# A change to a kernel

A Trainium2 kernel in Tile for eight cores. Each change is traced through the code before it is run; then its result is given, and at the end why.

## The inputs

From the reference program:

~~~python
kernel_name = 'mk_decoder_postln_d1_seqx_r4_c0ace6'
~~~

The reference program's inputs, by name, type and shape, before any split over the cores:

~~~text
x: bfloat16 [4, 512, 256]
ctx_512: bfloat16 [4, 1024, 128]
L0_attn_Wq: bfloat16 [256, 1024]
L0_attn_Wk: bfloat16 [256, 1024]
L0_attn_Wv: bfloat16 [256, 1024]
L0_attn_Wo: bfloat16 [1024, 256]
L0_attn_bo: bfloat16 [256]
L0_xattn_Wk: bfloat16 [256, 256]
L0_xattn_bk: bfloat16 [256]
L0_xattn_Wq: bfloat16 [256, 256]
L0_xattn_bq: bfloat16 [256]
L0_xattn_Wv: bfloat16 [256, 256]
L0_xattn_bv: bfloat16 [256]
L0_xattn_Wck: bfloat16 [128, 256]
L0_xattn_bck: bfloat16 [256]
L0_xattn_Wcq: bfloat16 [256, 256]
L0_xattn_bcq: bfloat16 [256]
L0_xattn_Wcv: bfloat16 [128, 256]
L0_xattn_bcv: bfloat16 [256]
L0_xattn_Wp: bfloat16 [256, 256]
L0_xattn_bp: bfloat16 [256]
L0_ffn_w1: bfloat16 [1024, 256]
L0_ffn_conv_w: bfloat16 [1024, 1, 3]
L0_ffn_conv_b: bfloat16 [1024]
L0_ffn_w2: bfloat16 [256, 1024]
~~~

## The kernel

This version passes the check below. Parts that the changes do not touch are left out, as marked.

~~~python
import ml_dtypes
import numpy as np
import concourse.bass as bass
import concourse.tile as tile
from concourse import mybir
from concourse.libnrt import (
    PhysicalAddress,
    get_dma_mask_from_physical,
    logical_to_physical_core_id,
)
BF = mybir.dt.bfloat16
F16 = mybir.dt.float16
F32 = mybir.dt.float32
ALU = mybir.AluOpType
ACTF = mybir.ActivationFunctionType
AX = mybir.AxisListType
PE, DVE, POOL, SP, ACT = (
    mybir.EngineType.PE,
    mybir.EngineType.DVE,
    mybir.EngineType.Pool,
    mybir.EngineType.SP,
    mybir.EngineType.Activation,
)
NARM = 512
MAGIC = 1536.0
def input_shard_spec():
    return {}
# ... lines 28 to 50 left out
def kernel(tc, ins, outs):
    nc = tc.nc
    out = outs[0]
    G = [list(range(8))]
# ... lines 55 to 64 left out
    ):
        def t_(shape, dt, name):
            return big.tile(shape, dt, name=name)
# ... lines 68 to 70 left out
        def load_xk(a):
            for s in range(2):
                src = xv[bass.ds(b_sp, 1), bass.ds(p_sp if s == 0 else 1 - p_sp, 1), a]
                nc.sync.dma_start(out=xk[a][64 * s : 64 * s + 64], in_=src.squeeze(0).squeeze(0))
        cst = t_([128, 264], BF, "cst")
        nc.scalar.dma_start(out=cst[:], in_=ctab[:, :])
        def wload(eng, pid, name, key):
            w = t_([128, 2, 512], BF, name)
            eng.dma_start(
# ... lines 80 to 85 left out
        wq = wload(nc.scalar, pid_ac, "wq", "L0_attn_Wq")
# ... lines 87 to 112 left out
        bias = t_([128, 6, 2], BF, "bias")
# ... lines 114 to 120 left out
        nc.sync.dma_start(out=wcv[:], in_=ins["L0_xattn_Wcv"][:, :])
        def wload2(eng, name, key):
            w = t_([128, 2, 256], BF, name)
            eng.dma_start(out=w[:], in_=ins[key][:, :].rearrange("(k p) n -> p k n", p=128))
            return w
# ... lines 126 to 129 left out
        wp = wload2(nc.sync, "wp", "L0_xattn_Wp")
# ... lines 131 to 143 left out
        W = t_([128, 257, 2], BF, "W")
        wall = t_([128, 8, 1024], BF, "wall")
        wsr = t_([128, 8, 2], F32, "wsr")
        Gt = [t_([128, 8, 256], BF, f"G{t}") for t in range(2)]
        PF = [t_([128, 8, 128], BF, f"PF{i}") for i in range(4)]
        PD = [t_([128, 16, 128], BF, f"PD{i}") for i in range(2)]
# ... lines 150 to 153 left out
        V = [t_([128, 8, 65], BF, f"V{k}") for k in range(4)]
# ... lines 155 to 159 left out
        mhalf = t_([128, 2], F32, "mhalf")
# ... lines 161 to 177 left out
        ident16 = t_([128, 128], F16, "ident16")
# ... lines 179 to 191 left out
        ):
# ... lines 193 to 197 left out
            def send(parts_fn):
                for arm in tc.SwitchCoreId([POOL], n=NARM):
                    r = arm.logical % 8
                    pnc, rid, mask = _peer(arm, r ^ 1)
                    for o, i, sem in parts_fn(r):
                        cc.remote_dma(o, i, remote_sem=sem, pid=pnc, routing_id=rid, dma_engine_mask=mask)
            def psS(name="S"):
                return ps.tile([128, 2, 512], F32, name=name, tag="S")
            def psO(shape, name="O"):
                return ps.tile(shape, F32, name=name, tag="O", bufs=2)
            def psT(shape, dt, name="T"):
                return ps.tile(shape, dt, name=name, tag="T", bufs=2)
            def vcopy(o, i):
                nc.vector.tensor_copy(out=o, in_=i)
            def scopy(o, i):
                nc.scalar.copy(out=o, in_=i)
            def warm(n):
                st = psT([128, 512], F32, "warm")
                for i in range(n):
                    nc.tensor.matmul(st[:], wz[:, 0:128], wz[:], start=True, stop=True)
            bgq = []
            def bg(n):
                for g in list(bgq):
                    if n <= 0:
                        return
                    try:
                        cost = next(g)
                    except StopIteration:
                        bgq.remove(g)
                        continue
                    n -= 1 if cost is None else cost
            def drain():
                while bgq:
                    bg(99)
            def run(g):
                for _ in g:
                    pass
            pend = []
            now = [0]
            def step(score, kind, scale, pvs, n_bg, mask=None):
                st = psS()
                score(st)
                if kind == "F":
                    P = nextP("F")
                    nc.scalar.activation(
                        out=P[:].rearrange("p a b -> p (a b)"),
                        in_=st[:].rearrange("p a b -> p (a b)"),
                        func=ACTF.Exp,
                        scale=scale,
                    )
                else:
                    P = nextP("D")
                    nc.scalar.activation(
                        out=P[:, :, 64:128],
                        in_=st[:].rearrange("p a (h c) -> p (a h) c", h=8),
                        func=ACTF.Exp,
                        scale=scale,
                    )
                bg(n_bg)
                flush(now[0])
                lag = 1
                if mask is not None:
                    def apply(P):
                        if kind == "F":
                            v = P[:, :, 0:64]
                            m = mask.rearrange("p (o c) -> p o c", o=1).to_broadcast([128, 8, 64])
                        else:
                            v = P[:, :, 64:128].rearrange("p (a s h) c -> p a s h c", a=2, s=2)
                            m = mask
                        if kind == "F":
                            nc.vector.tensor_tensor(out=v, in0=v, in1=m, op=ALU.mult)
                        else:
                            for a in range(2):
                                nc.vector.tensor_tensor(out=v[:, a], in0=v[:, a], in1=m, op=ALU.mult)
                    pend.append((now[0] + 1, apply, P))
                    lag = 2
                pend.extend([(now[0] + lag, f, P) for f in pvs])
                now[0] += 1
                return P
            def flush(upto=1 << 30):
                todo = [e for e in pend if e[0] <= upto]
                pend[:] = [e for e in pend if e[0] > upto]
                for _, f, P in sorted(todo, key=lambda e: e[0]):
                    f(P)
            KT = [t_([128, 4, 256], BF, f"KT{a}") for a in range(2)]
            QT = [t_([128, 4, 2, 2, 64], BF, f"QT{a}") for a in range(2)]
            xT = [t_([128, 2, 256], BF, f"xT{a}") for a in range(2)]
            def make_xT(a):
# ... lines 286 to 291 left out
                vcopy(xT[a][:], tp[:])
            def proj_bank(a, w, dst, bank, ce, st):
                for j in range(2):
                    hp = 2 * bank + j
# ... lines 296 to 299 left out
                ce(dst[:, 2 * bank : 2 * bank + 2], st[:])
            def qflat(a):
                return QT[a][:].rearrange("p h k s i -> p h (k s i)")
            def projv(kb, ce):
                a, k = kb // 2, kb % 2
                st = psT([128, 512], F32, "projv")
                for kt in range(2):
                    nc.tensor.matmul(
                        st[:], xT[a][:, kt, k * 128 : k * 128 + 128], wv[:, kt], start=kt == 0, stop=kt == 1
                    )
                ce(V[kb][:, :, 0:64], st[:].rearrange("p (h d) -> p h d", h=8))
            Rall = t_([128, 96], F32, "Rall")
            def mask4(m, n):
                return m.rearrange("p (s o) c -> p s o c", o=1).to_broadcast([128, n, 4, 64])
            def l1_score(s, kb, t):
                def score(st):
                    for hp in range(4):
                        for h in range(2):
                            nc.tensor.matmul(
                                st[:, h, hp * 128 : hp * 128 + 128],
                                KT[kb // 2][64 * h : 64 * h + 64, hp, (kb % 2) * 128 : (kb % 2) * 128 + 128],
                                QT[t][64 * h : 64 * h + 64, hp, :, s, :],
                                start=hp == 0,
                                stop=hp == 3,
                            )
                return score
            def l1_diag_score(t):
                def score(st):
                    for hp in range(4):
                        for h in range(2):
                            nc.tensor.matmul(
                                st[:, h].rearrange("p (s x c) -> p s x c", s=2, x=4)[:, :, hp, :],
                                KT[t][64 * h : 64 * h + 64, hp, 128:256],
                                QT[t][64 * h : 64 * h + 64, hp, 1, :, :],
                                start=hp == 0,
                                stop=hp == 3,
                            )
                return score
            Oc = {}
            def l1_pv(P, key, kb, s, first, last):
                if first:
                    Oc[key] = [psO([128, 4, 65]) for _ in range(2)]
                O = Oc[key]
                for j in range(8):
                    seg = (j % 2) * 4 + j // 2 if s is None else (j % 2) * 8 + s * 4 + j // 2
                    nc.tensor.matmul(
                        O[j // 4][:, j % 4, :],
                        P[:, seg, :],
                        V[kb][:, j, :],
                        start=first and j % 4 == 0,
                        stop=last and j % 4 == 3,
                    )
            def l1_norm(key):
                s, t = key
                O = Oc[key]
                On = work.tile([128, 8, 64], BF, name="On")
                for q in range(2):
                    c0 = (t * 2 + s) * 8 + 4 * q
                    r = Rall[:, c0 : c0 + 4].rearrange("p (h o) -> p h o", o=1)
                    nc.vector.reciprocal(out=r, in_=O[q][:, :, 64:65])
                    nc.vector.tensor_tensor(
                        out=On[:, 4 * q : 4 * q + 4],
                        in0=O[q][:, :, 0:64],
                        in1=r.to_broadcast([128, 4, 64]),
                        op=ALU.mult,
                    )
                return On
            xb = t_([128, 2, 256], F32, "xb")
            xbr = t_([128, 2, 256], F32, "xbr")
            x1p = [t_([128, 256], F32, f"x1p{t}") for t in range(2)]
            x1To = [t_([128, 2, 128], BF, f"x1To{t}") for t in range(2)]
            qzc = [[t_([128, 8, 128], BF, f"qzc{t}{g}") for g in range(2)] for t in range(2)]
# ... lines 372 to 374 left out
            def ln_stats(z, name):
                st6 = work.tile([128, 6], F32, name=f"st{name}")
                mv = work.tile([128, 2], F32, name=f"mv{name}")
                rs = work.tile([128, 1], F32, name=f"rs{name}")
                nc.vector.bn_stats(out=st6[:], in_=z)
                nc.vector.bn_aggr(out=mv[:], in_=st6[:])
                nc.vector.tensor_scalar(out=rs[:], in0=mv[:, 1:2], scalar1=1e-5, scalar2=None, op0=ALU.add)
                nc.gpsimd.tensor_tensor(out=rs[:], in0=rs[:], in1=mhalf[:, 0:1], op=ALU.pow)
                return mv, rs
            def ln_apply(o, z, mv, rs):
                nc.vector.tensor_scalar(
                    out=o, in0=z, scalar1=mv[:, 0:1], scalar2=rs[:], op0=ALU.subtract, op1=ALU.mult
                )
            def transpose2(src):
                tp = psT([128, 2, 128], BF)
                for kt in range(2):
                    nc.tensor.transpose(tp[:, kt], src[:, kt * 128 : kt * 128 + 128], ident)
                return tp
            def g_qproj(wt, bi, t, qz):
                st = psT([128, 2, 128], F32, "q")
                qs = work.tile([128, 2, 128], BF, name="qs")
                for g in range(2):
                    for kt in range(2):
                        nc.tensor.matmul(
                            st[:, g], wt[:, kt, g * 128 : g * 128 + 128], x1To[t][:, kt], start=kt == 0, stop=kt == 1
                        )
                for g in range(2):
                    nc.vector.tensor_scalar(
                        out=qs[:, g], in0=st[:, g], scalar1=bias[:, bi, g : g + 1], scalar2=None, op0=ALU.add
                    )
                for g in range(2):
                    for q in range(2):
                        nc.vector.tensor_tensor(
                            out=qz[g][:, 4 * q : 4 * q + 4],
                            in0=qs[:, g : g + 1].to_broadcast([128, 4, 128]),
                            in1=hmB[:, 4 * q : 4 * q + 4],
                            op=ALU.mult,
                        )
                    yield
            def g_l1(key, On):
                s, t = key
                yield 0
                tp = psT([128, 4, 128], BF)
                for hp in range(4):
                    nc.tensor.transpose(tp[:, hp], On[:, 2 * hp : 2 * hp + 2].rearrange("p a b -> p (a b)"), ident)
                OT = work.tile([128, 4, 128], BF, name="OT")
                vcopy(OT[:], tp[:])
                yield
                acc = psT([128, 256], F32, "acc")
                for hp in range(4):
                    nc.tensor.matmul(acc[:], OT[:, hp], wo[:, hp], start=hp == 0, stop=hp == 3)
                if s == 1:
                    snd = work.tile([128, 256], BF, name="snd")
                    vcopy(snd[:], acc[:])
                    send(lambda r: [(rcv1[t][:], snd[:], s_rcv1[t])])
                    cc.wait_inc(s_rcv1[t], 16, acquire=[rcv1[t][:]])
                    nc.gpsimd.tensor_tensor(out=xbr[:, t], in0=xb[:, t], in1=rcv1[t][:], op=ALU.add)
                    return
                nc.vector.tensor_tensor(out=zz[t][:], in0=acc[:], in1=xbr[:, t], op=ALU.add)
                mv, rs = ln_stats(zz[t][:], "1")
                yield
                yield 0
                x1b = work.tile([128, 256], BF, name="x1b")
                ln_apply(x1b[:], zz[t][:], mv, rs)
                tp = transpose2(x1b)
                vcopy(x1To[t][:], tp[:])
                send(lambda r: [(x1Tp[t][:], x1To[t][:], s_x1[t])])
                cc.wait_inc(s_x1[t], 16, acquire=[x1Tp[t][:]])
                yield
                yield from g_qproj(wcq, 0, t, qzc[t])
                x1 = work.tile([128, 256], F32, name="x1")
                ln_apply(x1[:], zz[t][:], mv, rs)
                if t == 0:
                    yield
                    yield from g_bpv()
                nc.gpsimd.tensor_tensor(out=x1p[t][:], in0=x1[:], in1=bpv[:], op=ALU.add)
            ctxT = [t_([128, 512], BF, f"ctxT{i}") for i in range(2)]
            KcT = [[t_([128, 512], BF, f"KcT{g}{i}") for i in range(2)] for g in range(2)]
            def ctx_half(i, ce=vcopy):
                tp = psT([128, 512], BF)
                for k in range(4):
                    nc.tensor.transpose(tp[:, k * 128 : k * 128 + 128], ctx_sb[:, 4 * i + k], ident)
                ce(ctxT[i][:], tp[:])
            def ctx_k(g, i, act=False):
                st = psT([128, 512], F32, "kc")
                nc.tensor.matmul(st[:], wck[:, g * 128 : g * 128 + 128], ctxT[i][:], start=True, stop=True)
                if act:
                    nc.scalar.activation(out=KcT[g][i][:], in_=st[:], func=ACTF.Identity, bias=bias[:, 2, g : g + 1])
                else:
                    nc.vector.tensor_scalar(
                        out=KcT[g][i][:], in0=st[:], scalar1=bias[:, 2, g : g + 1], scalar2=None, op0=ALU.add
                    )
            def ctx_v(k2, ce=vcopy):
                st = psT([128, 2, 256], F32, "vc")
                for i in range(2):
                    kb = 2 * k2 + i
                    nc.tensor.matmul(
                        st[:, i], ctxT[kb // 4][:, (kb % 4) * 128 : (kb % 4) * 128 + 128], wcv[:], start=True, stop=True
                    )
                ce(Vc[k2][:, :, :, 0:16], st[:].rearrange("p a (h d) -> p a h d", h=16))
            def g_ctx(i):
                ctx_half(i)
                yield
                ctx_k(0, i)
                yield
                ctx_k(1, i)
                yield
                ctx_v(2 * i)
                yield
                ctx_v(2 * i + 1)
                yield
            def g_one(*fs):
                for f in fs:
                    f()
                    yield
            bpv = t_([128, 256], F32, "bpv")
            def g_bpv():
                bvs = t_([128, 2], BF, "bvs")
                nc.gpsimd.tensor_tensor(out=bvs[:], in0=bias[:, 4], in1=bias[:, 5], op=ALU.add)
                bvb = t_([128, 2, 128], BF, "bvb")
                nc.gpsimd.tensor_copy(
                    out=bvb[:], in_=bvs[:].rearrange("p (g o) -> p g o", o=1).to_broadcast([128, 2, 128])
                )
                yield
                st = psT([128, 256], F32, "bpv")
                for kt in range(2):
                    nc.tensor.matmul(st[:], bvb[:, kt], wp[:, kt], start=kt == 0, stop=kt == 1)
                nc.vector.tensor_tensor(out=bpv[:], in0=st[:], in1=bpb[:], op=ALU.add)
                yield
            warm(11)
            make_xT(0)
            for bank in range(2):
                pt = psT if bank == 0 else lambda sh, dt, nm: psO(sh, nm)
                proj_bank(0, wk, KT[0][:], bank, scopy, pt([128, 2, 256], F32, "pk"))
                proj_bank(0, wq, qflat(0), bank, vcopy, pt([128, 2, 256], F32, "pq"))
            make_xT(1)
            for t in range(2):
                nc.gpsimd.tensor_tensor(out=xb[:, t], in0=xo[:, t], in1=bob[:], op=ALU.add)
            def pb(w, dst, bank, ce):
                return lambda: proj_bank(1, w, dst, bank, ce, psT([128, 2, 256], F32, "proj"))
            def finish(key):
                bgq.insert(0, g_l1(key, l1_norm(key)))
            bgq.append(g_one(lambda: projv(0, vcopy), lambda: projv(1, vcopy)))
            bgq.append(g_one(pb(wq, qflat(1), 0, vcopy), pb(wq, qflat(1), 1, vcopy)))
            mf = [msk[:, s_] for s_ in range(2)]
            md = mask4(msk[:], 2)
            m2 = msk[:, 0:1, :].to_broadcast([128, 8, 64]).rearrange("p (s h) c -> p s h c", s=2)
            step(l1_score(1, 0, 0), "F", 0.125, [lambda P: l1_pv(P, (1, 0), 0, None, True, False)], 2, mf[1])
            def d0(P):
                l1_pv(P, (1, 0), 1, 1, False, True)
                finish((1, 0))
            PD0 = step(l1_diag_score(0), "D", 0.125, [d0], 2, md)
            def f0(P):
                l1_pv(P, (0, 0), 0, None, True, False)
                l1_pv(PD0, (0, 0), 1, 0, False, True)
                finish((0, 0))
            step(l1_score(0, 0, 0), "F", 0.125, [f0], 2, mf[0])
            bgq.append(
                g_one(
                    pb(wk, KT[1][:], 0, scopy),
                    pb(wk, KT[1][:], 1, scopy),
                )
            )
            bgq.append(g_one(lambda: projv(2, vcopy), lambda: projv(3, vcopy)))
            bgq.append(g_ctx(0))
            def pv_t1(s, kb, first):
                def f(P):
                    l1_pv(P, (s, 1), kb, None, first, False)
                return f
            for kb in range(3):
                step(l1_score(1, kb, 1), "F", 0.125, [pv_t1(1, kb, kb == 0)], 2, mf[1] if kb == 2 else None)
            def d1(P):
                l1_pv(P, (1, 1), 3, 1, False, True)
                finish((1, 1))
            PD1 = step(l1_diag_score(1), "D", 0.125, [d1], 2, md)
            step(l1_score(0, 2, 1), "F", 0.125, [pv_t1(0, 2, True)], 2, mf[0])
            step(l1_score(0, 0, 1), "F", 0.125, [pv_t1(0, 0, False)], 2)
            def f1(P):
                l1_pv(P, (0, 1), 1, None, False, False)
                l1_pv(PD1, (0, 1), 3, 0, False, True)
                finish((0, 1))
            step(l1_score(0, 1, 1), "F", 0.125, [f1], 2)
            y = [t_([128, 16, 16], F32, f"y{t}") for t in range(2)]
            yb = [t_([128, 16, 16], BF, f"yb{t}") for t in range(2)]
            def l2_norm(O, t, base, first):
                c0 = base + 16 * t
                r = Rall[:, c0 : c0 + 16].rearrange("p (h o) -> p h o", o=1)
                nc.vector.reciprocal(out=r, in_=O[:, :, 16:17])
                rb = r.to_broadcast([128, 16, 16])
                if first:
                    nc.vector.tensor_tensor(out=y[t][:], in0=O[:, :, 0:16], in1=rb, op=ALU.mult)
                else:
                    tmp = work.tile([128, 16, 16], F32, name="ytmp")
                    nc.vector.tensor_tensor(out=tmp[:], in0=O[:, :, 0:16], in1=rb, op=ALU.mult)
                    nc.vector.tensor_tensor(out=yb[t][:], in0=y[t][:], in1=tmp[:], op=ALU.add)
            def l2_score(kmat, qz):
                def score(st):
                    for bank in range(2):
                        nc.tensor.matmul(st[:, bank], kmat, qz[:, 4 * bank : 4 * bank + 4, :], start=True, stop=True)
                return score
            def l2_pv(P, key, vmat, h0, n, first, last):
                if first:
                    Oc[key] = psO([128, 16, 17])
                O = Oc[key]
                for j in range(n):
                    nc.tensor.matmul(
                        O[:, h0 + j, :], P[:, j, :], vmat[:, h0 + j, :], start=first and j == 0, stop=last and j == n - 1
                    )
            def cross_step(t, kb, g, n_bg):
                def f(P):
                    l2_pv(P, ("c", t), Vc[kb // 2][:, kb % 2], 8 * g, 8, kb == 0 and g == 0, kb == 7 and g == 1)
                    if kb == 7 and g == 1:
                        l2_norm(Oc[("c", t)], t, 32, True)
                step(
                    l2_score(KcT[g][kb // 4][:, (kb % 4) * 128 : (kb % 4) * 128 + 128], qzc[t][g]),
                    "F",
                    0.25,
                    [f],
                    n_bg,
                )
            x1k = [t_([128, 2, 2, 2, 64], BF, f"x1k{t}") for t in range(2)]
            K2T = [[t_([128, 256], BF, f"K2T{g}{t}") for t in range(2)] for g in range(2)]
            def g_kv2(t):
# ... lines 598 to 624 left out
                yield
            def self_step(t, kb, g, n_bg, first, last):
                def f(P):
                    l2_pv(P, ("s", t), V2[kb // 2][:, kb % 2], 8 * g, 8, first, last)
                    if last:
                        l2_norm(Oc[("s", t)], t, 64, False)
                step(
                    l2_score(K2T[g][kb // 2][:, (kb % 2) * 128 : (kb % 2) * 128 + 128], qzs[t][g]),
                    "F",
                    0.25,
                    [f],
                    n_bg,
                    msk[:, 0] if kb == 2 * t else None,
                )
            def self_diag_step(t, n_bg, last):
                def score(st):
                    for g in range(2):
                        nc.tensor.matmul(
                            st[:, g], K2T[g][t][:, 128:256], qzs[t][g][:, :, 64:128], start=True, stop=True
                        )
                def f(P):
                    l2_pv(P, ("s", t), V2[t][:, 1], 0, 16, False, last)
                    if last:
                        l2_norm(Oc[("s", t)], t, 64, False)
                step(score, "D", 0.25, [f], n_bg, m2)
# ... lines 650 to 664 left out
            def g_ffn_weights():
# ... lines 666 to 680 left out
                for i in range(2):
                    neg = work.tile([128, 256], BF, name="neg")
# ... lines 683 to 701 left out
                yield
                tp = psT([128, 8, 128], BF)
                for kt in range(2):
                    for j in range(3):
                        nc.tensor.transpose(tp[:, kt * 3 + j], wtap[:, j, kt * 128 : kt * 128 + 128], ident)
                for dt_ in range(2):
                    nc.tensor.transpose(tp[:, 6 + dt_], wqi[1][:, dt_ * 128 : dt_ * 128 + 128], ident)
                vcopy(wmine[:], tp[:].rearrange("p a b -> p (a b)"))
                inc = cc.remote_dma_broadcast_einops(wall[:], wmine[:], remote_sem=s_wall, repeat="R p f -> S p R f")
                cc.wait_inc(s_wall, inc, acquire=[wall[:]])
                yield
            x2 = [t_([128, 256], F32, f"x2{t}") for t in range(2)]
            xqT = [t_([128, 128, 2], BF, f"xqT{t}") for t in range(2)]
            def g_l2_out(t):
                tp = transpose2(yb[t][:].rearrange("p h d -> p (h d)"))
                yT = work.tile([128, 2, 128], BF, name="yT")
                vcopy(yT[:], tp[:])
                yield
                acc = psT([128, 256], F32, "accp")
                for kt in range(2):
                    nc.tensor.matmul(acc[:], yT[:, kt], wp[:, kt], start=kt == 0, stop=kt == 1)
                z = work.tile([128, 256], F32, name="z2")
                nc.vector.tensor_tensor(out=z[:], in0=acc[:], in1=x1p[t][:], op=ALU.add)
                mv, rs = ln_stats(z[:], "2")
                zc = work.tile([128, 256], F32, name="zc")
                nc.vector.tensor_scalar(out=zc[:], in0=z[:], scalar1=mv[:, 0:1], scalar2=None, op0=ALU.subtract)
                am = work.tile([128, 5], F32, name="am")
                nc.vector.tensor_reduce(
                    out=am[:, 0:1], in_=zc[:], axis=AX.X, op=ALU.max, apply_absolute_value=True
                )
                yield
                yield 0
                nc.vector.tensor_scalar(
                    out=am[:, 1:2], in0=am[:, 0:1], scalar1=rs[:], scalar2=1e-5, op0=ALU.mult, op1=ALU.max
                )
                nc.vector.reciprocal(out=am[:, 2:3], in_=am[:, 1:2])
                nc.vector.tensor_scalar(
                    out=am[:, 3:4], in0=am[:, 2:3], scalar1=rs[:], scalar2=127.0, op0=ALU.mult, op1=ALU.mult
                )
                nc.vector.tensor_scalar(
                    out=am[:, 4:5],
                    in0=am[:, 1:2],
                    scalar1=wmean[:, 0:1],
                    scalar2=1.0 / 127,
                    op0=ALU.mult,
                    op1=ALU.mult,
                )
                xr = work.tile([128, 256], F16, name="xr")
                xq = work.tile([128, 256], BF, name="xq")
                nc.vector.tensor_scalar(
                    out=xr[:], in0=zc[:], scalar1=am[:, 3:4], scalar2=MAGIC, op0=ALU.mult, op1=ALU.add
                )
                nc.vector.tensor_scalar(
                    out=xq[:], in0=xr[:], scalar1=MAGIC, scalar2=am[:, 4:5], op0=ALU.subtract, op1=ALU.mult
                )
                yield
                tp = transpose2(xq)
                vcopy(xqT[t][:], tp[:].rearrange("p k c -> p c k"))
                def wparts(r):
                    o = (1 if r % 2 else 0) + 128 * t
                    return [(W[:, o : o + 128, :], xqT[t][:], s_w[t])]
                send(wparts)
                cc.wait_inc(s_w[t], 16, acquire=[W[:]])
                nc.vector.tensor_scalar(out=x2[t][:], in0=zc[:], scalar1=rs[:], scalar2=None, op0=ALU.mult)
                yield
            drain()
            bgq.append(g_ctx(1))
            for kb in range(8):
                for g in range(2):
                    cross_step(0, kb, g, 2)
                    if (kb, g) == (3, 1):
                        bgq.append(g_qproj(wq2, 1, 0, qzs[0]))
                        bgq.append(g_kv2(0))
                        bgq.append(g_wsum())
            drain()
            bgq.append(g_ffn_weights())
            self_step(0, 0, 0, 1, True, False)
            self_step(0, 0, 1, 1, False, False)
            self_diag_step(0, 1, True)
            for kb in range(8):
                for g in range(2):
                    cross_step(1, kb, g, 1)
                    if (kb, g) == (1, 0):
                        bgq.append(g_l2_out(0))
                    if (kb, g) == (4, 0):
                        bgq.append(g_qproj(wq2, 1, 1, qzs[1]))
                        bgq.append(g_kv2(1))
            drain()
            for g in range(2):
                self_step(1, 2, g, 0, g == 0, False)
            self_diag_step(1, 0, False)
            for kb in range(2):
                for g in range(2):
                    self_step(1, kb, g, 0, False, kb == 1 and g == 1)
            flush()
            stf = {}
            def ffn_mm(t, hh, j):
                c0 = t * 128
                for kt in range(2):
                    lhs = (W[:, c0 : c0 + 128, kt], xqT[t][:, :, kt], W[:, c0 + 1 : c0 + 129, kt])[j]
                    rhs = wall[:, hh * 4 : hh * 4 + 4, (kt * 3 + j) * 128 : (kt * 3 + j) * 128 + 128]
                    nc.tensor.matmul(stf[t, hh], lhs, rhs, start=False, stop=(kt == 1 and j == 2))
            def ffn_bias(t, hh):
                nc.tensor.matmul(stf[t, hh], e0, cbp[:, hh * 512 : hh * 512 + 512], start=True, stop=False)
            warm(4)
            lo = g_l2_out(1)
            next(lo)
            next(lo)
            sb = [psS("ffn") for _ in range(2)]
            for hh in range(2):
                stf[0, hh] = sb[hh][:, 0]
                ffn_bias(0, hh)
                ffn_mm(0, hh, 1)
                ffn_mm(0, hh, 0)
            for hh in range(2):
                stf[1, hh] = psO([128, 512], "ffn")[:]
                ffn_bias(1, hh)
            run(lo)
            for hh in range(2):
                ffn_mm(1, hh, 1)
            for hh in range(2):
                ffn_mm(0, hh, 2)
            for hh in range(2):
                ffn_mm(1, hh, 0)
                ffn_mm(1, hh, 2)
            h2, hx = {}, {}
            def ffn_act(t):
                hm2 = work.tile([128, 2], F32, name="hm2")
                ths = []
                for hh in range(2):
                    th = work.tile([128, 512], F32, name=f"th{hh}")
                    nc.scalar.activation(out=th[:], in_=stf[t, hh], func=ACTF.Tanh, scale=0.5)
                    ths.append(th)
                for hh in range(2):
                    h2[t, hh] = work.tile([128, 512], F32, name=f"h2{hh}")
                    nc.vector.scalar_tensor_tensor(
                        out=h2[t, hh][:], in0=ths[hh][:], scalar=1.0, in1=stf[t, hh], op0=ALU.add, op1=ALU.mult
                    )
                    nc.vector.tensor_reduce(
                        out=hm2[:, hh : hh + 1], in_=h2[t, hh][:], axis=AX.X, op=ALU.max, apply_absolute_value=True
                    )
                hm_ = work.tile([128, 4], F32, name="hmx")
                nc.vector.tensor_tensor(out=hm_[:, 0:1], in0=hm2[:, 0:1], in1=hm2[:, 1:2], op=ALU.max)
                nc.vector.tensor_scalar(
                    out=hm_[:, 1:2], in0=hm_[:, 0:1], scalar1=2e-5, scalar2=1.0 / 127, op0=ALU.max, op1=ALU.mult
                )
                nc.vector.reciprocal(out=hm_[:, 2:3], in_=hm_[:, 1:2])
                nc.vector.tensor_scalar(
                    out=hm_[:, 3:4],
                    in0=hm_[:, 1:2],
                    scalar1=wmean[:, 1:2],
                    scalar2=0.5,
                    op0=ALU.mult,
                    op1=ALU.mult,
                )
                hx[t] = hm_
            fo = {}
            def ffn_quant(t):
                fo[t] = sb[t][:, 1, 0:256]
                hrs = []
                for hh in range(2):
                    hr = work.tile([128, 512], F16, name=f"hr{hh}")
                    nc.vector.tensor_scalar(
                        out=hr[:], in0=h2[t, hh][:], scalar1=hx[t][:, 2:3], scalar2=MAGIC, op0=ALU.mult, op1=ALU.add
                    )
                    hrs.append(hr)
                for hh in range(2):
                    tp = psT([128, 4, 128], F16, "ht")
                    for ho in range(4):
                        nc.tensor.transpose(tp[:, ho], hrs[hh][:, ho * 128 : ho * 128 + 128], ident16[:])
                    hq = work.tile([128, 4, 128], BF, name=f"hq{hh}")
                    nc.scalar.activation(out=hq[:], in_=tp[:], func=ACTF.Copy, bias=-MAGIC)
                    for ho in range(4):
                        nc.tensor.matmul(
                            fo[t],
                            hq[:, ho],
                            wall[:, hh * 4 + ho, 768:1024],
                            start=hh == 0 and ho == 0,
                            stop=hh == 1 and ho == 3,
                        )
            def ffn_out(t):
                z3 = work.tile([128, 256], F32, name="z3")
                nc.vector.scalar_tensor_tensor(
                    out=z3[:], in0=fo[t], scalar=hx[t][:, 3:4], in1=x2[t][:], op0=ALU.mult, op1=ALU.add
                )
                mv, rs = ln_stats(z3[:], "3")
                ob = t_([128, 256], BF, f"ob{t}")
                ln_apply(ob[:], z3[:], mv, rs)
                for arm in tc.SwitchCoreId([POOL], n=NARM):
                    r = arm.logical % 8
                    if r:
                        pnc, rid, mask = _peer(arm, 0)
                        cc.remote_dma(
                            Gt[t][:, r, :], ob[:], remote_sem=s_g[t], pid=pnc, routing_id=rid, dma_engine_mask=mask
                        )
                    else:
                        base = arm.logical
                        total = 0
                        for q in range(1, 8):
                            ph = logical_to_physical_core_id(base + q, arm.node_id_4)
                            total += bin(get_dma_mask_from_physical(ph, arm.pa.phys)).count("1")
                        cc.wait_inc(s_g[t], total, acquire=[Gt[t][:]])
                ov = out[:, :, :].rearrange("b (t i two) d -> t i b (two d)", two=2, i=128)
                nc.sync.dma_start(out=ov[t, :, 0, 0:256], in_=ob[:])
                gv = Gt[t][:].rearrange("p (b two) d -> p b (two d)", two=2)
                nc.scalar.dma_start(out=ov[t, :, 0, 256:512], in_=Gt[t][:, 1, :])
                nc.sync.dma_start(out=ov[t, :, 1:3], in_=gv[:, 1:3])
                nc.scalar.dma_start(out=ov[t, :, 3], in_=gv[:, 3])
            ffn_act(0)
            ffn_quant(0)
            ffn_act(1)
            ffn_out(0)
            ffn_quant(1)
            ffn_out(1)
~~~

## The check

Each version is built for the chip and then run in the instruction-level simulator with its race detector on. The run must end, and the outputs must be finite and agree with the reference within bounds. A version can fail by a data race, a semaphore race, a deadlock, NaN or inf, wrong values, a read of memory that it has not written, or a refusal by the build. The simulator fills memory that was never written with NaN and refuses most reads of bytes that still belong to an earlier tile. Tile gives a tile its slot at its first write; tiles of one tag take their slots in the order in which the code first writes them, while other ready work may be reordered; a deadlock over slots is found when the kernel is built.

## Change 1, to the kernel above

~~~diff
--- before.py
+++ after.py
@@ -229,6 +229,10 @@
             def drain():
                 while bgq:
                     bg(99)
+            done = set()
+            def drain_until(key):
+                while key not in done:
+                    bg(99)
             def run(g):
                 for _ in g:
                     pass
@@ -255,6 +259,8 @@
                     )
                 bg(n_bg)
                 flush(now[0])
+                if n_bg > 1:
+                    bg(n_bg - 1)
                 lag = 1
                 if mask is not None:
                     def apply(P):
@@ -378,8 +384,7 @@
                 rs = work.tile([128, 1], F32, name=f"rs{name}")
                 nc.vector.bn_stats(out=st6[:], in_=z)
                 nc.vector.bn_aggr(out=mv[:], in_=st6[:])
-                nc.vector.tensor_scalar(out=rs[:], in0=mv[:, 1:2], scalar1=1e-5, scalar2=None, op0=ALU.add)
-                nc.gpsimd.tensor_tensor(out=rs[:], in0=rs[:], in1=mhalf[:, 0:1], op=ALU.pow)
+                nc.gpsimd.tensor_scalar(out=rs[:], in0=mv[:, 1:2], scalar1=1e-5, scalar2=-0.5, op0=ALU.add, op1=ALU.pow)
                 return mv, rs
             def ln_apply(o, z, mv, rs):
                 nc.vector.tensor_scalar(
@@ -442,11 +447,11 @@
                 cc.wait_inc(s_x1[t], 16, acquire=[x1Tp[t][:]])
                 yield
                 yield from g_qproj(wcq, 0, t, qzc[t])
+                done.add(key)
+                if t == 0:
+                    yield from g_bpv()
                 x1 = work.tile([128, 256], F32, name="x1")
                 ln_apply(x1[:], zz[t][:], mv, rs)
-                if t == 0:
-                    yield
-                    yield from g_bpv()
                 nc.gpsimd.tensor_tensor(out=x1p[t][:], in0=x1[:], in1=bpv[:], op=ALU.add)
             ctxT = [t_([128, 512], BF, f"ctxT{i}") for i in range(2)]
             KcT = [[t_([128, 512], BF, f"KcT{g}{i}") for i in range(2)] for g in range(2)]
@@ -480,6 +485,7 @@
                 ctx_k(1, i)
                 yield
                 ctx_v(2 * i)
+                done.add(("ctx", i))
                 yield
                 ctx_v(2 * i + 1)
                 yield
@@ -488,14 +494,13 @@
                     f()
                     yield
             bpv = t_([128, 256], F32, "bpv")
+            bvs = t_([128, 2], BF, "bvs")
+            nc.gpsimd.tensor_tensor(out=bvs[:], in0=bias[:, 4], in1=bias[:, 5], op=ALU.add)
+            bvb = t_([128, 2, 128], BF, "bvb")
+            nc.gpsimd.tensor_copy(
+                out=bvb[:], in_=bvs[:].rearrange("p (g o) -> p g o", o=1).to_broadcast([128, 2, 128])
+            )
             def g_bpv():
-                bvs = t_([128, 2], BF, "bvs")
-                nc.gpsimd.tensor_tensor(out=bvs[:], in0=bias[:, 4], in1=bias[:, 5], op=ALU.add)
-                bvb = t_([128, 2, 128], BF, "bvb")
-                nc.gpsimd.tensor_copy(
-                    out=bvb[:], in_=bvs[:].rearrange("p (g o) -> p g o", o=1).to_broadcast([128, 2, 128])
-                )
-                yield
                 st = psT([128, 256], F32, "bpv")
                 for kt in range(2):
                     nc.tensor.matmul(st[:], bvb[:, kt], wp[:, kt], start=kt == 0, stop=kt == 1)
@@ -515,7 +520,7 @@
             def finish(key):
                 bgq.insert(0, g_l1(key, l1_norm(key)))
             bgq.append(g_one(lambda: projv(0, vcopy), lambda: projv(1, vcopy)))
-            bgq.append(g_one(pb(wq, qflat(1), 0, vcopy), pb(wq, qflat(1), 1, vcopy)))
+            bgq.append(g_one(pb(wq, qflat(1), 0, scopy), pb(wq, qflat(1), 1, scopy)))
             mf = [msk[:, s_] for s_ in range(2)]
             md = mask4(msk[:], 2)
             m2 = msk[:, 0:1, :].to_broadcast([128, 8, 64]).rearrange("p (s h) c -> p s h c", s=2)
@@ -535,7 +540,7 @@
                     pb(wk, KT[1][:], 1, scopy),
                 )
             )
-            bgq.append(g_one(lambda: projv(2, vcopy), lambda: projv(3, vcopy)))
+            bgq.append(g_one(lambda: projv(2, scopy), lambda: projv(3, scopy)))
             bgq.append(g_ctx(0))
             def pv_t1(s, kb, first):
                 def f(P):
@@ -554,19 +559,32 @@
                 l1_pv(PD1, (0, 1), 3, 0, False, True)
                 finish((0, 1))
             step(l1_score(0, 1, 1), "F", 0.125, [f1], 2)
-            y = [t_([128, 16, 16], F32, f"y{t}") for t in range(2)]
-            yb = [t_([128, 16, 16], BF, f"yb{t}") for t in range(2)]
+            yc = [t_([128, 16, 16], BF, f"yc{t}") for t in range(2)]
+            ys = [t_([128, 16, 16], BF, f"ys{t}") for t in range(2)]
             def l2_norm(O, t, base, first):
                 c0 = base + 16 * t
                 r = Rall[:, c0 : c0 + 16].rearrange("p (h o) -> p h o", o=1)
                 nc.vector.reciprocal(out=r, in_=O[:, :, 16:17])
                 rb = r.to_broadcast([128, 16, 16])
+                dst = yc if first else ys
+                nc.vector.tensor_tensor(out=dst[t][:], in0=O[:, :, 0:16], in1=rb, op=ALU.mult)
                 if first:
-                    nc.vector.tensor_tensor(out=y[t][:], in0=O[:, :, 0:16], in1=rb, op=ALU.mult)
-                else:
-                    tmp = work.tile([128, 16, 16], F32, name="ytmp")
-                    nc.vector.tensor_tensor(out=tmp[:], in0=O[:, :, 0:16], in1=rb, op=ALU.mult)
-                    nc.vector.tensor_tensor(out=yb[t][:], in0=y[t][:], in1=tmp[:], op=ALU.add)
+                    bgq.insert(0, g_cross_out(t))
+            def out_proj(src):
+                tp = transpose2(src[:].rearrange("p h d -> p (h d)"))
+                yT = work.tile([128, 2, 128], BF, name="yT")
+                vcopy(yT[:], tp[:])
+                yield
+                acc = psT([128, 256], F32, "accp")
+                for kt in range(2):
+                    nc.tensor.matmul(acc[:], yT[:, kt], wp[:, kt], start=kt == 0, stop=kt == 1)
+                return acc
+            def g_cross_out(t):
+                yield 0
+                acc = yield from out_proj(yc[t])
+                nc.vector.tensor_tensor(out=x1p[t][:], in0=acc[:], in1=x1p[t][:], op=ALU.add)
+                done.add(("c", t))
+                yield
             def l2_score(kmat, qz):
                 def score(st):
                     for bank in range(2):
@@ -713,36 +731,30 @@
             x2 = [t_([128, 256], F32, f"x2{t}") for t in range(2)]
             xqT = [t_([128, 128, 2], BF, f"xqT{t}") for t in range(2)]
             def g_l2_out(t):
-                tp = transpose2(yb[t][:].rearrange("p h d -> p (h d)"))
-                yT = work.tile([128, 2, 128], BF, name="yT")
-                vcopy(yT[:], tp[:])
-                yield
-                acc = psT([128, 256], F32, "accp")
-                for kt in range(2):
-                    nc.tensor.matmul(acc[:], yT[:, kt], wp[:, kt], start=kt == 0, stop=kt == 1)
+                acc = yield from out_proj(ys[t])
                 z = work.tile([128, 256], F32, name="z2")
                 nc.vector.tensor_tensor(out=z[:], in0=acc[:], in1=x1p[t][:], op=ALU.add)
                 mv, rs = ln_stats(z[:], "2")
                 zc = work.tile([128, 256], F32, name="zc")
                 nc.vector.tensor_scalar(out=zc[:], in0=z[:], scalar1=mv[:, 0:1], scalar2=None, op0=ALU.subtract)
                 am = work.tile([128, 5], F32, name="am")
+                nc.gpsimd.tensor_scalar(
+                    out=am[:, 1:2], in0=rs[:], scalar1=-1.0, scalar2=1e-5, op0=ALU.pow, op1=ALU.mult
+                )
                 nc.vector.tensor_reduce(
                     out=am[:, 0:1], in_=zc[:], axis=AX.X, op=ALU.max, apply_absolute_value=True
                 )
                 yield
                 yield 0
                 nc.vector.tensor_scalar(
-                    out=am[:, 1:2], in0=am[:, 0:1], scalar1=rs[:], scalar2=1e-5, op0=ALU.mult, op1=ALU.max
-                )
-                nc.vector.reciprocal(out=am[:, 2:3], in_=am[:, 1:2])
-                nc.vector.tensor_scalar(
-                    out=am[:, 3:4], in0=am[:, 2:3], scalar1=rs[:], scalar2=127.0, op0=ALU.mult, op1=ALU.mult
-                )
+                    out=am[:, 2:3], in0=am[:, 0:1], scalar1=am[:, 1:2], scalar2=1.0 / 127, op0=ALU.max, op1=ALU.mult
+                )
+                nc.vector.reciprocal(out=am[:, 3:4], in_=am[:, 2:3])
                 nc.vector.tensor_scalar(
                     out=am[:, 4:5],
-                    in0=am[:, 1:2],
-                    scalar1=wmean[:, 0:1],
-                    scalar2=1.0 / 127,
+                    in0=am[:, 2:3],
+                    scalar1=rs[:],
+                    scalar2=wmean[:, 0:1],
                     op0=ALU.mult,
                     op1=ALU.mult,
                 )
@@ -762,9 +774,10 @@
                     return [(W[:, o : o + 128, :], xqT[t][:], s_w[t])]
                 send(wparts)
                 cc.wait_inc(s_w[t], 16, acquire=[W[:]])
+                yield
                 nc.vector.tensor_scalar(out=x2[t][:], in0=zc[:], scalar1=rs[:], scalar2=None, op0=ALU.mult)
-                yield
-            drain()
+            drain_until((0, 0))
+            drain_until(("ctx", 0))
             bgq.append(g_ctx(1))
             for kb in range(8):
                 for g in range(2):
@@ -782,17 +795,19 @@
                 for g in range(2):
                     cross_step(1, kb, g, 1)
                     if (kb, g) == (1, 0):
+                        drain_until(("c", 0))
                         bgq.append(g_l2_out(0))
                     if (kb, g) == (4, 0):
                         bgq.append(g_qproj(wq2, 1, 1, qzs[1]))
                         bgq.append(g_kv2(1))
             drain()
             for g in range(2):
-                self_step(1, 2, g, 0, g == 0, False)
-            self_diag_step(1, 0, False)
+                self_step(1, 2, g, 1, g == 0, False)
+            self_diag_step(1, 1, False)
             for kb in range(2):
                 for g in range(2):
-                    self_step(1, kb, g, 0, False, kb == 1 and g == 1)
+                    self_step(1, kb, g, 1, False, kb == 1 and g == 1)
+            drain()
             flush()
             stf = {}
             def ffn_mm(t, hh, j):
@@ -816,7 +831,8 @@
             for hh in range(2):
                 stf[1, hh] = psO([128, 512], "ffn")[:]
                 ffn_bias(1, hh)
-            run(lo)
+            for _ in range(3):
+                next(lo)
             for hh in range(2):
                 ffn_mm(1, hh, 1)
             for hh in range(2):
@@ -824,61 +840,71 @@
             for hh in range(2):
                 ffn_mm(1, hh, 0)
                 ffn_mm(1, hh, 2)
-            h2, hx = {}, {}
-            def ffn_act(t):
-                hm2 = work.tile([128, 2], F32, name="hm2")
-                ths = []
+            magic = t_([128, 1], F32, "magic")
+            nc.gpsimd.memset(magic[:], MAGIC)
+            th, h2, hx, hr, hq = {}, {}, {}, {}, {}
+            hm2 = [t_([128, 2], F32, f"hm2{t}") for t in range(2)]
+            for t in range(2):
+                hx[t] = t_([128, 4], F32, f"hx{t}")
                 for hh in range(2):
-                    th = work.tile([128, 512], F32, name=f"th{hh}")
-                    nc.scalar.activation(out=th[:], in_=stf[t, hh], func=ACTF.Tanh, scale=0.5)
-                    ths.append(th)
-                for hh in range(2):
-                    h2[t, hh] = work.tile([128, 512], F32, name=f"h2{hh}")
-                    nc.vector.scalar_tensor_tensor(
-                        out=h2[t, hh][:], in0=ths[hh][:], scalar=1.0, in1=stf[t, hh], op0=ALU.add, op1=ALU.mult
-                    )
-                    nc.vector.tensor_reduce(
-                        out=hm2[:, hh : hh + 1], in_=h2[t, hh][:], axis=AX.X, op=ALU.max, apply_absolute_value=True
-                    )
-                hm_ = work.tile([128, 4], F32, name="hmx")
-                nc.vector.tensor_tensor(out=hm_[:, 0:1], in0=hm2[:, 0:1], in1=hm2[:, 1:2], op=ALU.max)
+                    th[t, hh] = t_([128, 512], F32, f"th{t}{hh}")
+                    h2[t, hh] = t_([128, 512], F32, f"h2{t}{hh}")
+                    hr[t, hh] = t_([128, 512], F16, f"hr{t}{hh}")
+                    hq[t, hh] = t_([128, 4, 128], BF, f"hq{t}{hh}")
+            def f_tanh(t, hh):
+                nc.scalar.activation(out=th[t, hh][:], in_=stf[t, hh], func=ACTF.Tanh, scale=0.5)
+            def f_h2(t, hh):
+                nc.vector.scalar_tensor_tensor(
+                    out=h2[t, hh][:], in0=th[t, hh][:], scalar=1.0, in1=stf[t, hh], op0=ALU.add, op1=ALU.mult
+                )
+            def f_max(t, hh):
+                nc.vector.tensor_reduce(
+                    out=hm2[t][:, hh : hh + 1], in_=h2[t, hh][:], axis=AX.X, op=ALU.max, apply_absolute_value=True
+                )
+            def f_scale1(t):
+                nc.vector.tensor_tensor(out=hx[t][:, 0:1], in0=hm2[t][:, 0:1], in1=hm2[t][:, 1:2], op=ALU.max)
+            def f_scale2(t):
                 nc.vector.tensor_scalar(
-                    out=hm_[:, 1:2], in0=hm_[:, 0:1], scalar1=2e-5, scalar2=1.0 / 127, op0=ALU.max, op1=ALU.mult
-                )
-                nc.vector.reciprocal(out=hm_[:, 2:3], in_=hm_[:, 1:2])
+                    out=hx[t][:, 1:2], in0=hx[t][:, 0:1], scalar1=2e-5, scalar2=1.0 / 127, op0=ALU.max, op1=ALU.mult
+                )
+            def f_scale3(t):
+                nc.vector.reciprocal(out=hx[t][:, 2:3], in_=hx[t][:, 1:2])
+            def f_scale4(t):
                 nc.vector.tensor_scalar(
-                    out=hm_[:, 3:4],
-                    in0=hm_[:, 1:2],
+                    out=hx[t][:, 3:4],
+                    in0=hx[t][:, 1:2],
                     scalar1=wmean[:, 1:2],
                     scalar2=0.5,
                     op0=ALU.mult,
                     op1=ALU.mult,
                 )
-                hx[t] = hm_
-            fo = {}
-            def ffn_quant(t):
-                fo[t] = sb[t][:, 1, 0:256]
-                hrs = []
-                for hh in range(2):
-                    hr = work.tile([128, 512], F16, name=f"hr{hh}")
+            def f_round(t, hh, act):
+                if act:
+                    nc.scalar.activation(
+                        out=hr[t, hh][:], in_=h2[t, hh][:], func=ACTF.Identity, bias=magic[:], scale=hx[t][:, 2:3]
+                    )
+                else:
                     nc.vector.tensor_scalar(
-                        out=hr[:], in0=h2[t, hh][:], scalar1=hx[t][:, 2:3], scalar2=MAGIC, op0=ALU.mult, op1=ALU.add
-                    )
-                    hrs.append(hr)
-                for hh in range(2):
-                    tp = psT([128, 4, 128], F16, "ht")
-                    for ho in range(4):
-                        nc.tensor.transpose(tp[:, ho], hrs[hh][:, ho * 128 : ho * 128 + 128], ident16[:])
-                    hq = work.tile([128, 4, 128], BF, name=f"hq{hh}")
-                    nc.scalar.activation(out=hq[:], in_=tp[:], func=ACTF.Copy, bias=-MAGIC)
-                    for ho in range(4):
-                        nc.tensor.matmul(
-                            fo[t],
-                            hq[:, ho],
-                            wall[:, hh * 4 + ho, 768:1024],
-                            start=hh == 0 and ho == 0,
-                            stop=hh == 1 and ho == 3,
-                        )
+                        out=hr[t, hh][:], in0=h2[t, hh][:], scalar1=hx[t][:, 2:3], scalar2=MAGIC, op0=ALU.mult, op1=ALU.add
+                    )
+            fo = [sb[t][:, 1, 0:256] for t in range(2)]
+            def f_quant(t, hh, act):
+                tp = psT([128, 4, 128], F16, "ht")
+                for ho in range(4):
+                    nc.tensor.transpose(tp[:, ho], hr[t, hh][:, ho * 128 : ho * 128 + 128], ident16[:])
+                if act:
+                    nc.scalar.activation(out=hq[t, hh][:], in_=tp[:], func=ACTF.Copy, bias=-MAGIC)
+                else:
+                    nc.vector.tensor_scalar(out=hq[t, hh][:], in0=tp[:], scalar1=-MAGIC, scalar2=None, op0=ALU.add)
+            def f_w2(t, hh):
+                for ho in range(4):
+                    nc.tensor.matmul(
+                        fo[t],
+                        hq[t, hh][:, ho],
+                        wall[:, hh * 4 + ho, 768:1024],
+                        start=hh == 0 and ho == 0,
+                        stop=hh == 1 and ho == 3,
+                    )
             def ffn_out(t):
                 z3 = work.tile([128, 256], F32, name="z3")
                 nc.vector.scalar_tensor_tensor(
@@ -907,9 +933,37 @@
                 nc.scalar.dma_start(out=ov[t, :, 0, 256:512], in_=Gt[t][:, 1, :])
                 nc.sync.dma_start(out=ov[t, :, 1:3], in_=gv[:, 1:3])
                 nc.scalar.dma_start(out=ov[t, :, 3], in_=gv[:, 3])
-            ffn_act(0)
-            ffn_quant(0)
-            ffn_act(1)
+            for t in range(2):
+                for hh in range(2):
+                    f_tanh(t, hh)
+            f_h2(0, 0)
+            f_max(0, 0)
+            f_h2(0, 1)
+            f_max(0, 1)
+            run(lo)
+            f_scale1(0)
+            f_h2(1, 0)
+            f_scale2(0)
+            f_max(1, 0)
+            f_scale3(0)
+            f_round(0, 0, True)
+            f_round(0, 1, True)
+            f_h2(1, 1)
+            f_scale4(0)
+            f_max(1, 1)
+            for hh in range(2):
+                f_quant(0, hh, True)
+            for hh in range(2):
+                f_w2(0, hh)
+            f_scale1(1)
+            f_scale2(1)
+            f_scale3(1)
+            f_round(1, 0, False)
+            f_round(1, 1, True)
+            f_scale4(1)
+            f_quant(1, 0, False)
+            f_quant(1, 1, True)
+            for hh in range(2):
+                f_w2(1, hh)
             ffn_out(0)
-            ffn_quant(1)
             ffn_out(1)
~~~

### Trace

1. The hunks, in order.
- `done`, `drain_until(key)`: trace-time bookkeeping over `bgq`.
- `step`: a further `bg(n_bg - 1)` after `flush` when `n_bg > 1`.
- `ln_stats`: Vector add plus Pool `pow` become one Pool `tensor_scalar` on `mv`, `rs`.
- `g_l1`: `done.add(key)`; `g_bpv` moves ahead of `x1`.
- `g_ctx`: `done.add(("ctx", i))` after `ctx_v(2 * i)`.
- `bvs`, `bvb`: built up front.
- `pb(wq..)` and `projv(2)`, `projv(3)`: `scopy` for `vcopy`.
- `y`/`yb`/`ytmp` become `yc`/`ys`; new `out_proj`, `g_cross_out` (tag T, `yT`, `x1p`).
- `g_l2_out`: uses `ys`; new `am` arithmetic; a yield before `x2`.
- Main loop: `drain()` becomes two `drain_until`; self steps of t=1 get `n_bg` 1 and a `drain()`.
- FFN tail: `th`, `h2`, `hr`, `hq`, `hx`, `hm2`, `magic` as `big` tiles, new interleaving, `lo` split.

2. Pool `tensor_scalar` in `ln_stats`: (var + 1e-5)^-0.5, as before. `mv` and `rs` are SBUF F32, so the Trainium skill's ban on Pool touching PSUM is not met. `pow` was already a Pool op here. Closed.

3. Are the first steps still fed, now that `bg` order differs? One `bg(n)` call advances each generator at most once. Numbering steps from 0:
- step 0: `bg(2)` does projv0 and the first wq bank; `bg(1)` does projv1.
- step 1: second wq bank, so `QT[1]` is whole before step 3.
- step 3: `bg(2)` does wk bank 0 and projv2; flush runs `d0` (lag 2 from step 1) and inserts (1,0); `bg(1)` passes its `yield 0` and does wk bank 1. `KT[1]` is first read at step 5.
- step 4: (1,0) transposes, projv3; flush runs `f0`, inserting (0,0); `bg(1)` passes `yield 0` of (0,0), then (1,0) sends and writes `xbr[:, 0]`; ctx_half(0).
- step 5: (0,0) transposes; then, in `bg(1)`, `zz[0]` reads `xbr[:, 0]`, written at step 4.
- step 6: `yield 0`, ctx_k(1,0); then `x1To[0]` and its send.
- step 7: q half 0, ctx_v(0) with its `done`; then q half 1.
- step 8: `done.add((0,0))`, `g_bpv` writes `bpv`; ctx_v(1); flush runs `d1`, inserts (1,1); `bg(1)` writes `x1p[0]`.
- step 9: (1,1) transposes, then writes `xbr[:, 1]`.
Every use has its writer earlier in the code.

4. Can `drain_until` spin forever, or return too early? By step 3 both keys are present after step 9 and `bgq` is empty, so both return at once. Cross step 10 reads `qzc[0]`, `KcT[g][0]` and at flush 11 `Vc[0]`, all written. `f1` is flushed at step 10, as it was pending across the old `drain()` too, and inserts (0,1). Its `zz[1]` at step 11 reads `xbr[:, 1]` from step 9, and `x1p[1]` around step 15 reads `bpv` from step 8. Context half 1 ends near step 13; it is needed at step 18.

5. Is `x1p[0]` updated in the right order? The last cross step of t=0 is step 25. Its `f` runs in flush 26, where `l2_norm` writes `yc[0]` and inserts `g_cross_out(0)`. Step 27 passes `yield 0`; step 28 does the transposes and `yT`; step 29 does `acc` and `x1p[0] = acc + x1p[0]`. The base `x1p[0]` came at step 8. `g_l2_out(0)` is appended after step 31, behind `drain_until(("c", 0))`, already met. `ys[0]` comes from the diagonal step 28 with lag 2, hence flush 30, before the append. Closed by that order.

6. The same for t=1: last cross step is 44, flush 45 inserts `g_cross_out(1)`. Steps 46, 47, 48 advance it through `x1p[1]`; step 49 removes it, before the new `drain()`. The last self step is 51, and the following `flush()` writes `ys[1]`. Then `next(lo)` starts `g_l2_out(1)`. Without `n_bg` 1 the `drain()` would still have finished the addition. Closed.

7. Could tag T deadlock through a tile held over a yield? `out_proj` copies `tp` to `yT` before its yield, and allocates `acc` after it; `return acc` reaches the caller with no yield between, and the next line reads it. Tag O: ("c",0) is normalised at 26, ("s",0) opens at 28, ("c",1) opens at 30 after ("s",0) is normalised in the same flush (appended earlier). Two slots suffice.

8. Is the linear split right? Old: (yc+ys)·wp + x1 + bpv. New: `x1p` gains yc·wp, then ys·wp is added; `bpv` counts once. Only bf16 rounding moves.

9. `am`: column 1 is 1e-5/rs, column 2 is max(am0, 1e-5/rs)/127, column 3 its reciprocal, i.e. 127·rs/max(am0·rs, 1e-5), as before. Column 4 is column 2 · rs · `wmean`, equal to the old value. `xr` and `xq` read columns 3 and 4, unchanged. The Pool write of column 1 reads `rs`, SBUF only, and its Vector reader is tracked by Tile.

10. `lo` has six yields: out_proj; am; `yield 0`; `xq`; send and wait; `x2`. Two nexts, then three, reach the `s_w[1]` wait and `xqT[1]` before `ffn_mm(1, hh, 1)` and the index-2 matmuls on `W`. `run(lo)` writes `x2[1]` before `ffn_out(1)`; `zc` and `rs` of that call have no later tile of the same name before it.

11. FFN tail writers: `hm2[t]` columns by `f_max(t, 0)` and `f_max(t, 1)` before `f_scale1(t)`, for both t. `hx` columns 1, 2, 3 follow in sequence, and `f_round` comes after `f_scale3`. `magic` is memset before. `hr` feeds `f_quant`, `hq` feeds `f_w2`, each with its own t, hh tile. The names h200, hm20, th00 do not coincide.

12. Are the operands legal? An ACTIVATE takes scale and bias as [128,1] pointer operands by the Trainium skill's ScalarE page, so `bias=magic[:]`, `scale=hx[t][:, 2:3]` stand. 1536 ± 127 in fp16 steps by 1, so rounding is kept. The Vector `f_quant(1, 0)` reads fp16 in PSUM and writes SBUF; the PSUM page allows a read of any dtype at its alignment.

13. PSUM banks: `fo[t]` is bank 1 of `sb[t]`, `stf[0, hh]` bank 0, `stf[1, hh]` in tag O. Each `fo` group runs hh 0 then 1 with `start` once, alone in its bank. No `first_mm` clears another group's bits.

14. Early `bvs` reads `bias`, whose load falls in left-out lines between its declaration and this point; the printed code does not show it. The FFN tiles add 24 KiB to `big` while 12 KiB per `work` buffer go; the printed tiles are well below 208 KiB, though a full total cannot be formed. Pool waits: in the pair exchanges and broadcasts each send still precedes its own wait, identically on all cores, and no new Pool op stands between a wait and the send it needs.

15. Nothing failing was found. The riskiest new access is the read-modify-write of `x1p[t]` by `g_cross_out`, closed by the earlier write of its base (for `x1p[0]` at step 8) on one side and `drain_until(("c", 0))` or the new `drain()` on the other. What remains open is builder acceptance of Pool `pow` with immediates and small rounding shifts. The forecast is a pass.

Verdict before the run: it passes the check (chance of passing: 85 in 100).

### Result

The version was refused by the build.

~~~text
AssertionError: tensor_scalar on nc.gpsimd: op0=add and op1=pow must each be one of bypass, add, subtract, mult, max, min, is_equal, is_gt, is_ge, is_le, is_lt, the Pool engine's TENSOR_SCALAR op set (neuron-cc: NCC_IXCG966 "Instruction engine check failed (Pool)"; a bit-vector op pair is a Vector-engine-only form there, NCC_IBIR766). not_equal and the bit-vector ops run on nc.vector.tensor_scalar; divide, pow, mod and abs_max on neither engine's tensor_scalar
~~~

## Trying a fix

The message refuses an `nc.gpsimd.tensor_scalar` with `op0=add` and `op1=pow`: `pow` is outside the Pool engine's TENSOR_SCALAR set and is on neither engine's `tensor_scalar`. That pair is the fused line the change put into `ln_stats`. Before, Vector added 1e-5 and `nc.gpsimd.tensor_tensor` took the power from `mhalf`, a form the build accepted. Step 2 took the one for the other. The new write of `am[:, 1:2]` has the same slip, with `op0=ALU.pow` and `op1=ALU.mult`, and would be refused next. A repair can take both powers by `tensor_tensor` and leave only `add` and `mult` to `tensor_scalar`. Moving the fused op to Vector would not help. A column of -1.0 supplies the second exponent, so both calculations stay on Pool, as the change intends.

~~~diff
--- before.py
+++ after.py
@@ -385,5 +385,6 @@
                 nc.vector.bn_stats(out=st6[:], in_=z)
                 nc.vector.bn_aggr(out=mv[:], in_=st6[:])
-                nc.gpsimd.tensor_scalar(out=rs[:], in0=mv[:, 1:2], scalar1=1e-5, scalar2=-0.5, op0=ALU.add, op1=ALU.pow)
+                nc.gpsimd.tensor_scalar(out=rs[:], in0=mv[:, 1:2], scalar1=1e-5, scalar2=None, op0=ALU.add)
+                nc.gpsimd.tensor_tensor(out=rs[:], in0=rs[:], in1=mhalf[:, 0:1], op=ALU.pow)
                 return mv, rs
             def ln_apply(o, z, mv, rs):
@@ -729,4 +730,6 @@
                 cc.wait_inc(s_wall, inc, acquire=[wall[:]])
                 yield
+            negone = t_([128, 1], F32, "negone")
+            nc.gpsimd.memset(negone[:], -1.0)
             x2 = [t_([128, 256], F32, f"x2{t}") for t in range(2)]
             xqT = [t_([128, 128, 2], BF, f"xqT{t}") for t in range(2)]
@@ -739,7 +742,6 @@
                 nc.vector.tensor_scalar(out=zc[:], in0=z[:], scalar1=mv[:, 0:1], scalar2=None, op0=ALU.subtract)
                 am = work.tile([128, 5], F32, name="am")
-                nc.gpsimd.tensor_scalar(
-                    out=am[:, 1:2], in0=rs[:], scalar1=-1.0, scalar2=1e-5, op0=ALU.pow, op1=ALU.mult
-                )
+                nc.gpsimd.tensor_tensor(out=am[:, 1:2], in0=rs[:], in1=negone[:], op=ALU.pow)
+                nc.gpsimd.tensor_scalar(out=am[:, 1:2], in0=am[:, 1:2], scalar1=1e-5, scalar2=None, op0=ALU.mult)
                 nc.vector.tensor_reduce(
                     out=am[:, 0:1], in_=zc[:], axis=AX.X, op=ALU.max, apply_absolute_value=True
~~~

Both `pow` operations now use the `tensor_tensor` form that the earlier kernel built with, and the Pool `tensor_scalar` calls keep only `add` and `mult`, both on the message's list. The values are unchanged, and each operation stays on its own partitions. `negone` adds 4 bytes of data per partition before allocation padding. Remaining risks are the 24 KiB of new `big` tiles, a later build refusal that this one hid, and rounding; none shows in the printed code, so a pass is likely. Chance of passing: 80 in 100.

The patched version passed the check.

The run confirms that both rewritten powers and the rest of the change build and pass the check; the patched version was not run on a chip. The patch cures the fault. It gives up the fusion: `ln_stats` and the write of `am[:, 1:2]` each take two Pool instructions instead of one, and a tile `negone` is added. No run tested either place alone, so the refusal of the `am` line rests on the message's list.

## Why change 1 failed

The deciding rule comes from the message: both ops of a Pool `tensor_scalar` must be in a listed set. The set belongs to the instruction on its engine, so an op allowed to one instruction there may be barred to another.

Before the change, the power in `ln_stats` was protected by its form, a `tensor_tensor` with the exponent read from `mhalf[:, 0:1]`. The other place had no power at all: it multiplied by `rs` and clamped at 1e-5 on Vector.

On a chip. The build refuses this version, so no program exists and nothing reaches a chip.

The trace in hindsight. Step 2 went wrong. It closed the new `ln_stats` line with "`pow` was already a Pool op here", carrying the permission of one instruction over to another. The step checked memory and value, not the op set of the new instruction.

Step 9 repeated the gap: of the Pool write it checked the value, that `rs` lies in SBUF and that Tile tracks the reader, but not the ops. Step 12 asked whether operands are legal but visited only the FFN tail. Step 15 did name "builder acceptance of Pool `pow` with immediates" as open, yet still forecast a pass.

Step 10 also miscounts, without bearing on the result: the changed `g_l2_out` has five yields, not six, because the yield after `x2` moved to stand before it. The two and then three `next(lo)` calls use up all five, and `run(lo)` then writes `x2[1]` and ends, so the order that the step concludes still holds. Step 14 speaks of Pool waits, but a `cc.wait_inc` as written here executes nothing and holds no engine: it declares a count, for which this core's later accesses of the `acquire` buffers wait. That does not bear on the result either.

The printed code held a hint, not the rule: the old lines split the work into a Vector add and a Pool `tensor_tensor` against a tile named `mhalf`, a detour that a legal fused `tensor_scalar` would have made needless. The op list itself is first printed in the message. The patched version keeps the add on Pool and still passes, so the engine of the add was not at fault.

To carry over. When a change fuses two ops into one `tensor_scalar` or moves an op from `tensor_tensor` to `tensor_scalar`, check each of `op0` and `op1` against what that instruction allows on that engine. Pool `tensor_tensor` accepting `pow` does not mean Pool `tensor_scalar` does.
